# Ordering of the Scalar engine's attribute staging in PSUM after the index and cell preparation

A Trainium2 kernel in raw Bass, reviewed for correctness before it was run.

## The reference

~~~python
import numpy as np
import jax
import jax.numpy as jnp
def _softmax(x, axis=-1):
    return jax.nn.softmax(x, axis=axis)
def _gelu(x):
    return jax.nn.gelu(x, approximate=True)
def _silu(x):
    return jax.nn.silu(x)
def _sigmoid(x):
    return jax.nn.sigmoid(x)
def _layernorm(x, axis=-1, eps=1e-05):
    m = jnp.mean(x, axis=axis, keepdims=True)
    v = jnp.var(x, axis=axis, keepdims=True)
    return (x - m) / jnp.sqrt(v + eps)
def _scatter_add(tgt, idx, src, axis=0):
    return tgt.at[idx].add(src)
def _segment_sum(src, seg, n):
    return jax.ops.segment_sum(src, seg, n)
kernel_name = 'mk_gnn_preln_d2_gnn_r8_997d68'
def setup_inputs(seed: int=0):
    np.random.seed(seed)
    _w = jnp.asarray
    def _rec_inputs():
        import jax
        import jax.numpy as jnp
        _gk = jax.random.key(seed)
        x = -0.000202 + 1 * jax.random.normal(jax.random.fold_in(_gk, 1), (6250, 128), jnp.float32)
        src = jax.random.randint(jax.random.fold_in(_gk, 2), (100000,), 0, 6250, jnp.int32)
        dst = jnp.minimum((6250 * jax.random.uniform(jax.random.fold_in(_gk, 3), (100000,)) ** 2.0).astype(jnp.int32), 49999)
        _o = jnp.argsort(dst, stable=True)
        src = src[_o]
        dst = dst[_o]
        edge_attr_128 = 7.68618e-05 + 1.00005 * jax.random.normal(jax.random.fold_in(_gk, 11), (100000, 128), jnp.float32)
        return (x, src, dst, edge_attr_128)
    x, src, dst, edge_attr_128 = _rec_inputs()
    def _L0_gnn_setup():
        import jax, jax.numpy as jnp
        import numpy as np
        N_NODES = 6250
        BN_EPS = 1e-05
        def _gine_layer(x, src, dst, edge_attr, W1l, b1l, gl, bl, W2l, b2l):
            msg = jax.nn.relu(x[src] + edge_attr)
            agg = jax.ops.segment_sum(msg, dst, num_segments=N_NODES)
            h = (x + agg) @ W1l + b1l
            mu = jnp.mean(h, axis=0)
            var = jnp.mean(jnp.square(h - mu), axis=0)
            h = (h - mu) * jax.lax.rsqrt(var + BN_EPS) * gl + bl
            h = jax.nn.relu(h)
            h = jax.nn.relu(h @ W2l + b2l)
            return jax.nn.relu(h)
        key = jax.random.key(seed)
        ks = jax.random.split(key, 10)
        n, e, d, L = (N_NODES, 62500, 128, 2)
        x = jax.random.normal(ks[0], (n, d), dtype=jnp.float32)
        edge_index = jax.random.randint(ks[1], (2, e), 0, n, dtype=jnp.int64)
        edge_attr = jax.random.normal(ks[2], (e, d), dtype=jnp.float32)
        W1 = jax.random.normal(ks[3], (L, d, d), dtype=jnp.float32) * 0.05
        b1 = jax.random.normal(ks[4], (L, d), dtype=jnp.float32) * 0.02
        gamma = 1.0 + 0.1 * jax.random.normal(ks[5], (L, d), dtype=jnp.float32)
        beta = 0.1 * jax.random.normal(ks[6], (L, d), dtype=jnp.float32)
        W2 = jax.random.normal(ks[7], (L, d, d), dtype=jnp.float32) * 0.05
        b2 = jax.random.normal(ks[8], (L, d), dtype=jnp.float32) * 0.02
        return {'x': x, 'edge_index': edge_index, 'edge_attr': edge_attr, 'W1': W1, 'b1': b1, 'gamma': gamma, 'beta': beta, 'W2': W2, 'b2': b2}
    _L0_gnn_all = _L0_gnn_setup()
    _L0_gnn_in = {k: v for k, v in _L0_gnn_all.items() if k in ('W1', 'b1', 'gamma', 'beta', 'W2', 'b2')}
    del _L0_gnn_all
    def _L1_gnn_setup():
        import jax, jax.numpy as jnp
        import numpy as np
        N_NODES = 6250
        N_EDGES = 100000
        D = 128
        def _gin_conv(x, edge_index, wA, bA, wB, bB, eps):
            src, dst = (edge_index[0], edge_index[1])
            agg = jax.ops.segment_sum(x[src], dst, num_segments=x.shape[0])
            h = (1.0 + eps) * x + agg
            h = jax.nn.relu(h @ wA.T + bA) @ wB.T + bB
            return h
        key = jax.random.key(seed)
        ks = jax.random.split(key, 8)
        std = 1.0 / np.sqrt(D)
        inp = {'features': jax.random.normal(ks[0], (N_NODES, D), dtype=jnp.float32), 'edge_index': jax.random.randint(ks[1], (2, N_EDGES), 0, N_NODES, dtype=jnp.int64), 'w1a': jax.random.normal(ks[2], (D, D), dtype=jnp.float32) * std, 'b1a': jnp.zeros((D,), dtype=jnp.float32), 'w1b': jax.random.normal(ks[3], (D, D), dtype=jnp.float32) * std, 'b1b': jnp.zeros((D,), dtype=jnp.float32), 'eps1': jnp.float32(0.0), 'w2a': jax.random.normal(ks[4], (D, D), dtype=jnp.float32) * std, 'b2a': jnp.zeros((D,), dtype=jnp.float32), 'w2b': jax.random.normal(ks[5], (D, D), dtype=jnp.float32) * std, 'b2b': jnp.zeros((D,), dtype=jnp.float32), 'eps2': jnp.float32(0.0)}
        return inp
    _L1_gnn_all = _L1_gnn_setup()
    _L1_gnn_in = {k: v for k, v in _L1_gnn_all.items() if k in ('w1a', 'b1a', 'w1b', 'b1b', 'eps1', 'w2a', 'b2a', 'w2b', 'b2b', 'eps2')}
    del _L1_gnn_all
    return {'x': x, 'src': src, 'dst': dst, 'edge_attr_128': edge_attr_128, 'L0_gnn_W1': _L0_gnn_in['W1'], 'L0_gnn_b1': _L0_gnn_in['b1'], 'L0_gnn_gamma': _L0_gnn_in['gamma'], 'L0_gnn_beta': _L0_gnn_in['beta'], 'L0_gnn_W2': _L0_gnn_in['W2'], 'L0_gnn_b2': _L0_gnn_in['b2'], 'L1_gnn_w1a': _L1_gnn_in['w1a'], 'L1_gnn_b1a': _L1_gnn_in['b1a'], 'L1_gnn_w1b': _L1_gnn_in['w1b'], 'L1_gnn_b1b': _L1_gnn_in['b1b'], 'L1_gnn_eps1': _L1_gnn_in['eps1'], 'L1_gnn_w2a': _L1_gnn_in['w2a'], 'L1_gnn_b2a': _L1_gnn_in['b2a'], 'L1_gnn_w2b': _L1_gnn_in['w2b'], 'L1_gnn_b2b': _L1_gnn_in['b2b'], 'L1_gnn_eps2': _L1_gnn_in['eps2']}
def reference(x, src, dst, edge_attr_128, L0_gnn_W1, L0_gnn_b1, L0_gnn_gamma, L0_gnn_beta, L0_gnn_W2, L0_gnn_b2, L1_gnn_w1a, L1_gnn_b1a, L1_gnn_w1b, L1_gnn_b1b, L1_gnn_eps1, L1_gnn_w2a, L1_gnn_b2a, L1_gnn_w2b, L1_gnn_b2b, L1_gnn_eps2):
    import jax
    import jax.numpy as jnp
    def _L0_gnn_ref(x, edge_index, edge_attr, W1, b1, gamma, beta, W2, b2):
        import jax, jax.numpy as jnp
        import numpy as np
        N_NODES = 6250
        BN_EPS = 1e-05
        def _gine_layer(x, src, dst, edge_attr, W1l, b1l, gl, bl, W2l, b2l):
            msg = jax.nn.relu(x[src] + edge_attr)
            agg = jax.ops.segment_sum(msg, dst, num_segments=N_NODES)
            h = (x + agg) @ W1l + b1l
            mu = jnp.mean(h, axis=0)
            var = jnp.mean(jnp.square(h - mu), axis=0)
            h = (h - mu) * jax.lax.rsqrt(var + BN_EPS) * gl + bl
            h = jax.nn.relu(h)
            h = jax.nn.relu(h @ W2l + b2l)
            return jax.nn.relu(h)
        src, dst = (edge_index[0], edge_index[1])
        L = W1.shape[0]
        for l in range(L):
            x = _gine_layer(x, src, dst, edge_attr, W1[l], b1[l], gamma[l], beta[l], W2[l], b2[l])
        return x
    def _L1_gnn_ref(features, edge_index, w1a, b1a, w1b, b1b, eps1, w2a, b2a, w2b, b2b, eps2):
        import jax, jax.numpy as jnp
        import numpy as np
        N_NODES = 6250
        N_EDGES = 100000
        D = 128
        def _gin_conv(x, edge_index, wA, bA, wB, bB, eps):
            src, dst = (edge_index[0], edge_index[1])
            agg = jax.ops.segment_sum(x[src], dst, num_segments=x.shape[0])
            h = (1.0 + eps) * x + agg
            h = jax.nn.relu(h @ wA.T + bA) @ wB.T + bB
            return h
        x = jax.nn.relu(_gin_conv(features, edge_index, w1a, b1a, w1b, b1b, eps1))
        x = _gin_conv(x, edge_index, w2a, b2a, w2b, b2b, eps2)
        return x
    edge_index = jnp.stack([src, dst])
    h = jnp.maximum(_layernorm(x, axis=-1), 0.0)
    x = x + _L0_gnn_ref(h, edge_index, edge_attr_128, L0_gnn_W1, L0_gnn_b1, L0_gnn_gamma, L0_gnn_beta, L0_gnn_W2, L0_gnn_b2)
    h = jnp.maximum(_layernorm(x, axis=-1), 0.0)
    x = x + _L1_gnn_ref(h, edge_index, L1_gnn_w1a, L1_gnn_b1a, L1_gnn_w1b, L1_gnn_b1b, L1_gnn_eps1, L1_gnn_w2a, L1_gnn_b2a, L1_gnn_w2b, L1_gnn_b2b, L1_gnn_eps2)
    return x
_drawn_inputs = setup_inputs
def setup_inputs(seed=0):
    import zlib
    import numpy as np
    out = dict(_drawn_inputs(seed))
    spreads = {'L1_gnn_b1a': (0.0, 0.8),
     'L1_gnn_b1b': (0.0, 0.447),
     'L1_gnn_b2a': (0.0, 0.8),
     'L1_gnn_b2b': (0.0, 0.8)}
    factors = {'edge_attr_128': 8.0,
     'L0_gnn_b1': 8.0,
     'L0_gnn_gamma': 6.108,
     'L0_gnn_beta': 2.954,
     'L0_gnn_b2': 3.635}
    for name, (base, spread) in spreads.items():
        noise = np.random.default_rng([zlib.crc32(name.encode()), seed]).standard_normal(out[name].shape)
        drawn = base * np.exp(spread * noise) if base else spread * noise
        out[name] = jnp.asarray(drawn.astype(out[name].dtype))
    for name, factor in factors.items():
        out[name] = (out[name] * factor).astype(out[name].dtype)
    return out
~~~

## The kernel before

This version failed with a data race:

~~~text
PsumBankConflict: PSUM bank conflict (core 0): Activation WRITE(psG) and the earlier PE WRITE(psG) both use PSUM bank 3, partitions 0-31, and nothing orders them: the earlier instruction is PE instruction #106 and engine Activation is only synchronized with PE instructions through #89. Two engines may not access one 2048-byte PSUM bank within the same 32-partition quadrant at the same time, reads included and whether or not their bytes overlap (here partitions 0-127 on PE and 0-127 on Activation): the bank is one single-ported RAM per partition and the hardware does not arbitrate. On trn2 the NEFF runs to completion and NRT reports TRAINIUM_NC_ERROR_TYPE_PSUM_COLLISION (NRT_EXEC_COMPLETED_WITH_ERR, code 1004), a colliding read can return corrupted data and a colliding Activation or DVE write is mostly dropped; measured for every pairing of a PE write, an Activation read or write and a DVE read or write in one block, clean across quadrants and across banks. Order the two with a semaphore wait, or put them on different banks. (neuron-cc's scheduler fences such pairs, in a pass concourse does not run; Tile serializes the accesses to each PSUM bank.)
Prior Instruction I-20061 :  PE Matmult out=[dt.float32@psG_set+1992:[[2048, 128], [1, 8]]] in=[dt.float32@ident_set:[[128, 8], [1, 8]], dt.float32@hid_set+3968:[[6272, 8], [1, 128]]] start_tensor_calc=True stop_tensor_calc=True is_transpose=True tile_size=(32, 128) tile_position=(0, 0)  update:S[chunks_turned]++1
[cut]
~~~

Parts that the change does not touch are left out, as marked.

~~~python
from contextlib import ExitStack
from itertools import accumulate, groupby
from math import sqrt
import concourse.bass as bass
from concourse import mybir
ALU = mybir.AluOpType
ACT = mybir.ActivationFunctionType
AX_X = mybir.AxisListType.X
F32 = mybir.dt.float32
I32 = mybir.dt.int32
I16 = mybir.dt.int16
F16 = mybir.dt.float16
BF16 = mybir.dt.bfloat16
P = 128
NODES = 6250
EDGES = 100000
D = 128
EPP = 4
SUP = P * EPP
SUPERS = -(-EDGES // SUP)
TAIL_START = EDGES - SUP
OVERLAP = SUPERS * SUP - EDGES
SLOTS = 4
TURNS = SUPERS // SLOTS
HALVES = (range(0, 2), range(2, SLOTS))
WINDOWS = len(HALVES)
PAIRED = SUPERS // 2
WIN = 160
BLOCKS = -(-NODES // P)
PADDED = BLOCKS * P
ACC = PADDED + WIN
GB = 4
GROUPS = -(-BLOCKS // GB)
FIRST = P
SECOND = SUPERS - FIRST
LAST_BLOCK = NODES - (BLOCKS - 1) * P
SKIP = 34
COUNTED = SKIP * SLOTS
CHUNKS = COUNTED * EPP
CW = 40
CB = BLOCKS * CW
CBANKS = -(-CB // 512)
IOTA = CB // 2
# ... lines 44 to 56 left out
UNIT_SIZES = unit_sizes()
UNITS = len(UNIT_SIZES)
UNIT_END = list(accumulate(UNIT_SIZES))
UNIT_OF = [k for k, n in enumerate(UNIT_SIZES) for _ in range(n)]
UNIT_RUNS = []
# ... lines 62 to 64 left out
KEPT_TURNS = TURNS - SKIP
LEFT_PAIRS = KEPT_TURNS // 2
UPG = 12
KEPT = (LEFT_PAIRS + 1) * UPG
RING = 3
CELL_RING = 6
EDGE_TURNS = 2 * TURNS
LAYER_UNITS = [min(range(UNITS), key=lambda k: abs(2 * UNIT_END[k] - CHUNKS)) + 1, UNITS]
LAYER_CHUNKS = [0] + [UNIT_END[k - 1] for k in LAYER_UNITS]
COUNT_TURNS = TURNS - 2
# ... lines 75 to 83 left out
MOST_CHUNKS = max(len(turn_chunks(n)) for n in range(EDGE_TURNS))
SPLIT = [(0, 13), (13, 25), (25, 37), (37, BLOCKS)]
HALF_B = SPLIT[1][1]
PARTS = 3
LN_EPS = 1e-5
BN_EPS = 1e-5
LAYERS = 4
# ... lines 91 to 101 left out
def gnn_kernel(nc, x, src, dst, edge_attr, W1, b1, gamma, beta, W2, b2,
               w1a, b1a, w1b, b1b, eps1, w2a, b2a, w2b, b2b, eps2, out):
    with ExitStack() as ctx:
        ctx.enter_context(nc.allow_non_contiguous_dma(reason="columns of biases"))
        def sb(name, shape, dt=F32):
            return ctx.enter_context(nc.sbuf_tensor(name, shape, dt))
        def sem(name):
            return ctx.enter_context(nc.semaphore(name))
        count_store = nc.dram_tensor("count_store", [KEPT, P, CB], F16, kind="Internal").ap()
        table = nc.dram_tensor("node_table", [PADDED, D], F32, kind="Internal").ap()
# ... lines 112 to 185 left out
        psG = ctx.enter_context(nc.psum_tensor("psG", [P, 4, 512], F32))
        psA = ctx.enter_context(nc.psum_tensor("psA", [P, 4, 512], F32))
# ... lines 188 to 197 left out
        src_float = sem("src_float")
        src_cells = sem("src_cells")
        src_turned = sem("src_turned")
        src_ready = sem("src_ready")
# ... lines 202 to 211 left out
        chunks_turned = sem("chunks_turned")
        cell_shift_ready = sem("cell_shift_ready")
        cell_shift_turned = sem("cell_shift_turned")
        rounds_ready = sem("rounds_ready")
# ... lines 216 to 270 left out
        table_b = table.rearrange("(b p) d -> p b d", p=P)
        LG = GROUPS
        PARAMS = 16 * (2 * 6 + 4 + 3 + 1 + 2)
        CENTRED = (GROUPS - 4, GROUPS)
        LAG = 2
        NSPLIT = len(SPLIT)
        CHUNK_ROWS = ((0, FIRST), (1, COUNTED - FIRST))
        STAT_COLS = ((0, 0, 0, 3, 2, 0), (1, 0, 3, 1, 0, 256), (2, 1, 0, 1, 1, 256), (3, 1, 1, 3, 3, 0))
        CHUNK_COLS = (((0, 0), (3, 400)), ((2, 0), (3, 432)))
        def load_rounds(eng):
            eng.wait_ge(rounds_ready, 1)
            return eng.value_load(plan_i[0:1, 0:1], min_val=1, max_val=BLOCKS)
        def load_plan(eng):
            eng.wait_ge(plan_ready, 2)
            return (eng.value_load(plan_i[0:1, 1:2], min_val=0, max_val=SKIP),
                    eng.value_load(plan_i[0:1, 2:3], min_val=LEFT_PAIRS, max_val=TURNS // 2),
                    eng.value_load(plan_i[0:1, 3:4], min_val=0, max_val=1))
        def uses_before(layer, q, pairs):
            return (layer - 2) * (pairs + (1 - q))
        def groups_before(layer, pairs):
            return (layer - 2) * (pairs + 1)
        def pair_adds(rounds):
            return rounds * (2 * WINDOWS) + UPG
        def adds_before(layer, pairs, rounds):
            return (layer - 2) * (pairs * pair_adds(rounds) + rounds * WINDOWS + (2 * WINDOWS + UPG))
        block = ctx.enter_context(nc.Block())
        @block.sync
        def _(sp):
            def load_indices(arr, k, loaded):
                half = FIRST * SUP
                sp.dma_start(raw[:, k, :], arr[0:half].rearrange("(s e) -> s e", e=SUP)).then_inc(loaded, 16)
                sp.dma_start(raw[0:SECOND - 1, k + 1, :],
                             arr[half:half + (SECOND - 1) * SUP].rearrange("(s e) -> s e", e=SUP)).then_inc(loaded, 16)
                sp.dma_start(raw[SECOND - 1:SECOND, k + 1, :],
                             arr[TAIL_START:EDGES].rearrange("(s e) -> s e", s=1)).then_inc(loaded, 16)
            load_indices(src, 0, src_loaded)
            sp.wait_ge(pad_cleared, 1)
            for g in range(GROUPS):
                b0, nb = g * GB, len(group_blocks(g))
                if g < GROUPS - 1:
                    sp.dma_start(rows_x[:, b0:b0 + nb, :],
                                 x[b0 * P:(b0 + nb) * P, :].rearrange("(b p) d -> p b d", p=P)).then_inc(x_loaded[g], 16)
                else:
                    sp.dma_start(rows_x[0:LAST_BLOCK, b0, :], x[b0 * P:NODES, :]).then_inc(x_loaded[g], 16)
            load_indices(dst, 2, dst_loaded)
            for l in range(2):
                sp.dma_start(w_first[:, l, :], W1[l]).then_inc(params_loaded, 16)
                sp.dma_start(w_second[:, l, :], W2[l]).then_inc(params_loaded, 16)
                for dst_col, a in ((bias_first[:, l:l + 1], b1), (bias_second[:, l:l + 1], b2),
                                   (bn_gamma[:, l:l + 1], gamma), (bn_beta[:, l:l + 1], beta)):
                    sp.dma_start(dst_col, a[l:l + 1, :].rearrange("o d -> d o")).then_inc(params_loaded, 16)
            for k, a in enumerate((w1a, w1b, w2a, w2b)):
                sp.dma_start(w_rows[:, k, :], a).then_inc(params_loaded, 16)
            for dst_col, a in ((bias_first[:, 2:3], b1a), (bias_second[:, 2:3], b1b), (bias_first[:, 3:4], b2a)):
                sp.dma_start(dst_col, a.rearrange("(d o) -> d o", o=1)).then_inc(params_loaded, 16)
            sp.dma_start(bias_last[:, :], b2b.rearrange("(o d) -> o d", o=1).broadcast_to((P, D))).then_inc(params_loaded, 16)
            for k, a in enumerate((eps1, eps2)):
                sp.dma_start(eps_col[:, k:k + 1],
                             a.rearrange("(o e) -> o e", o=1).broadcast_to((P, 1))).then_inc(params_loaded, 16)
            def load_turn(n):
                k, t = n % TURNS, n % RING
                e0 = k * SLOTS * SUP
                most = SLOTS - 1
                sp.dma_start(ea[:, t, 0:most, :, :].rearrange("p u j d -> p u (j d)"),
                             edge_attr[e0:e0 + most * SUP, :].rearrange("(u p j) d -> p u (j d)", p=P, j=EPP)
                             ).then_inc(ea_loaded[t], 16)
                e1 = min(e0 + most * SUP, TAIL_START)
                sp.dma_start(ea[:, t, most, :, :].rearrange("p j d -> p (j d)"),
                             edge_attr[e1:e1 + SUP, :].rearrange("(p j) d -> p (j d)", j=EPP)
                             ).then_inc(ea_loaded[t], 16)
            def store_table(version):
                for g in range(GROUPS):
                    b0, nb = g * GB, len(group_blocks(g))
                    sp.wait_ge(rows_ready, version * LG + g + 1)
                    sp.dma_start(table_b[:, b0:b0 + nb, :], rows_h[:, b0:b0 + nb, :]).then_inc(table_written, 16)
            def edges(layer):
                for n in range(layer * TURNS, (layer + 1) * TURNS):
                    for k in turn_units(n):
                        sp.wait_ge(count_evicted, k + 1)
                        sp.dma_start(count_store[k], count_out[:, k % 2, :]).then_inc(count_stored[k % 2], 16)
                    if n + RING < EDGE_TURNS:
                        sp.wait_ge(scattered[n % 2], sp.snap(rounds * (n // 2 + 1) + 1))
                        load_turn(n + RING)
            def load_half(layer, k, h):
                group = 0 if isinstance(k, int) else sp.snap(k * use).with_bounds(min_val=0, max_val=LEFT_PAIRS)
                n = sp.snap(k + groups_before(layer, pairs) + 1)
                b = (slice(0, HALF_B * CW), slice(HALF_B * CW, CB))[h]
                sp.wait_ge(counts_used[h], n)
                sp.dma_start(counts[h][:, :, :],
                             count_store[bass.DynSlice(group * UPG, UPG), :, b].rearrange("s p c -> p s c")
                             ).then_inc(counts_loaded[h], 16)
            def load_counts(layer):
                sp.wait_ge(parts_ready, (layer - 1) * NSPLIT)
                load_half(layer, 0, 1)
                with sp.Fori(0, pairs) as k:
                    load_half(layer, k + 1, 0)
                    load_half(layer, k + 1, 1)
            load_turn(0)
            store_table(0)
            for n in range(1, RING):
                load_turn(n)
            rounds = load_rounds(sp)
            edges(0)
            store_table(1)
            edges(1)
            skipped, pairs, use = load_plan(sp)
            sp.wait_ge(cells_used, CHUNKS)
            for h in range(2):
                sp.wait_ge(count_stored[h], 16 * len(range(h, UNITS, 2)))
            load_half(2, 0, 0)
            store_table(2)
            load_counts(2)
            load_half(3, 0, 0)
            store_table(3)
            load_counts(3)
            for g in range(GROUPS):
                b0, nb = g * GB, len(group_blocks(g))
                sp.wait_ge(rows_ready, LAYERS * LG + g + 1)
                if g < GROUPS - 1:
                    sp.dma_start(out[b0 * P:(b0 + nb) * P, :].rearrange("(b p) d -> p b d", p=P),
                                 rows_h[:, b0:b0 + nb, :]).then_inc(out_written, 16)
                else:
                    sp.dma_start(out[b0 * P:NODES, :], rows_h[0:LAST_BLOCK, b0, :]).then_inc(out_written, 16)
            sp.wait_ge(out_written, 16 * GROUPS)
        @block.gpsimd
        def _(pool):
            nc.gpsimd.memset(rows_x[:, BLOCKS - 1, :], 0.0).then_inc(pad_cleared, 1)
            nc.gpsimd.memset(acc[:, PADDED:ACC], 0.0).then_inc(consts_made, 1)
            nc.gpsimd.memset(small_eps[:, :], LN_EPS).then_inc(consts_made, 1)
            nc.gpsimd.memset(ident[:, :], 0.0).then_inc(consts_made, 1)
            pool.wait_ge(consts_made, 3)
            nc.gpsimd.affine_select(out=ident[:, :], in_=ident[:, :], compare_op=ALU.not_equal, fill=1.0,
                                    base=0, pattern=[[-1, P]], channel_multiplier=1).then_inc(consts_made, 1)
            nc.gpsimd.iota(iota_c[:, :], pattern=[[1, IOTA]], base=0, channel_multiplier=0).then_inc(more_consts, 1)
            nc.gpsimd.iota(round_off[:, :], pattern=[[WIN, BLOCKS]], base=0, channel_multiplier=0,
                           allow_small_or_imprecise_dtypes=True).then_inc(more_consts, 1)
            nc.gpsimd.memset(ones_row[:, :], 1.0).then_inc(more_consts, 1)
            pool.wait_ge(src_ready, 2)
            for layer in range(2):
                pool.wait_ge(table_written, 16 * GROUPS * (layer + 1))
                for n in range(layer * TURNS, (layer + 1) * TURNS):
                    for u in range(SLOTS):
                        h = u // len(HALVES[0])
                        if n >= 2 and u == HALVES[h][0]:
                            pool.wait_ge(summed, (n - 2) * SLOTS + HALVES[h][-1] + 1)
                        for j in range(EPP):
                            s = (n % TURNS) * SLOTS + u
                            nc.gpsimd.indirect_dma_start(
                                xg[:, n % 2, u, j, :], None, table,
                                bass.IndirectOffsetOnAxis(ap=src_all[:, s, j:j + 1], axis=0),
                            ).then_inc(gathered[n % 2][u], 16)
            rounds = load_rounds(pool)
            skipped, pairs, use = load_plan(pool)
            for layer in range(2, LAYERS):
                pool.wait_ge(table_written, 16 * GROUPS * (layer + 1))
                def turn(k, q):
                    m = pool.snap(k + uses_before(layer, q, pairs))
                    pool.wait_ge(idx_ready[q], pool.snap(k + groups_before(layer, pairs) + 1))
                    pool.wait_ge(reduced[q], pool.snap(m * rounds + 1))
                    pool.sem_inc(slots_opened, 1)
                    for u in range(SLOTS):
                        for j in range(EPP):
                            nc.gpsimd.indirect_dma_start(
                                xg[:, q, u, j, :], None, table,
                                bass.IndirectOffsetOnAxis(ap=idx[:, q, u, j:j + 1], axis=0),
                            ).then_inc(row_gathered[q][u // len(HALVES[0])], 16)
                with pool.Fori(0, pairs) as k:
                    turn(k, 0)
                    turn(k, 1)
                turn(pairs, 0)
        @block.scalar
        def _(act):
            act.sem_inc(products_out, 1)
            for half in range(2):
                rows = (FIRST, SECOND)[half]
                act.wait_ge(src_turned, half + 1)
                act.copy(src_all[:, half * FIRST:half * FIRST + rows, :].rearrange("p s j -> p j s"),
                         psG[:, half, :].rearrange("p (j s) -> p j s", j=EPP)[:, :, 0:rows]).then_inc(src_ready, 1)
            def norm_rows(q, version):
                act.wait_ge(ln_var_ready, q + 1)
                act.activation(ln_rstd[:, :], ln_var[:, :], ACT.Sqrt, bias=small_eps[:, 0:1]).then_inc(ln_std_ready, 1)
                if version > 0:
                    act.wait_ge(table_written, 16 * LG * version)
                for g in range(CENTRED[q]):
                    for b in group_blocks(g):
                        last = act.activation(rows_h[:, b, :], rows_x[:, b, :], ACT.Relu, bias=ln_neg_mean[:, b:b + 1])
                    last.then_inc(centred, 1)
            def units_out(n):
                for k in turn_units(n):
                    act.wait_ge(cells_used, UNIT_END[k])
                    if k >= 2:
                        act.wait_ge(count_stored[k % 2], 16 * (k // 2))
                    act.copy(count_out[:, k % 2, :], psA[:, :, :].rearrange("p k c -> p (k c)")[:, 0:CB]
                             ).then_inc(count_evicted, 1)
            def stage_attributes(i):
                n, u = divmod(i, SLOTS)
                if u == 0:
                    act.wait_ge(ea_loaded[n % RING], 32 * (n // RING + 1))
                act.copy(ea_stage, ea[:, n % RING, u, :, :].rearrange("p j d -> p (j d)")).then_inc(ea_staged, 1)
            def edges(layer):
                act.wait_ge(cell_shift_ready, 1)
                stage_attributes(layer * TURNS * SLOTS)
                for n in range(layer * TURNS, (layer + 1) * TURNS):
                    t = n % RING
                    for slots in HALVES:
                        for u in slots:
                            i = n * SLOTS + u
                            act.wait_ge(summed, i + 1)
                            if i + 1 < (layer + 1) * TURNS * SLOTS:
                                stage_attributes(i + 1)
                        half = ea[:, t, slots[0]:slots[-1] + 1, :, :].rearrange("p u j d -> p (u j d)")
                        act.activation(half, half, ACT.Relu).then_inc(msg_ready, 1)
                    units_out(n)
            def first_indices(layer):
                if layer == 2:
                    act.wait_ge(src_ready, 2)
                    act.copy(src_all[:, SUPERS:SUPERS + SLOTS, :],
                             src_all[:, bass.DynSlice((skipped * SLOTS), SLOTS), :]).then_inc(src_ready, 1)
                    act.wait_ge(src_ready, 3)
                for q in range(2):
                    s = act.snap((skipped + q) * SLOTS).with_bounds(min_val=0, max_val=SUPERS - SLOTS)
                    act.copy(idx[:, q, :, :], src_all[:, bass.DynSlice(s, SLOTS), :]).then_inc(idx_ready[q], 1)
            def counted_edges(layer):
                def next_indices(k, q):
                    landed = act.snap((k + uses_before(layer, q, pairs) + 1) * (16 * EPP * len(HALVES[0])))
                    for h in range(WINDOWS):
                        act.wait_ge(row_gathered[q][h], landed)
                    s = act.snap((2 * k + skipped + (q + 2)) * SLOTS).with_bounds(min_val=0, max_val=SUPERS)
                    act.copy(idx[:, q, :, :], src_all[:, bass.DynSlice(s, SLOTS), :]).then_inc(idx_ready[q], 1)
                def product_out(k, adds):
                    g = act.snap(k + groups_before(layer, pairs))
                    act.wait_ge(counts_used[1], act.snap(g + 2))
                    act.wait_ge(added, act.snap(adds + 1))
                    act.copy(product[:, :, :], psA[:, 0, 0:UPG * CW].rearrange("p (s c) -> p s c", s=UPG)
                             ).then_inc(products_out, 1)
                before = act.snap(adds_before(layer, pairs, rounds) + 0 * rounds)
                product_out(0, before)
                with act.Fori(0, pairs) as k:
                    next_indices(k, 0)
                    next_indices(k, 1)
                    product_out(k + 1, act.snap(k * pair_adds(rounds) + rounds * WINDOWS + UPG + before))
            def split_features(layer):
                for c in range(NSPLIT + 1):
                    if c < NSPLIT:
                        a, b = SPLIT[c]
                        act.wait_ge(rows_ready, (layer + 1) * LG)
                        act.activation(xp[:, a:b, 0, :], rows_h[:, a:b, :], ACT.Copy,
                                       scale=use_counts[:, 0:1]).then_inc(hi_ready, 1)
                    if c > 0:
                        a, b = SPLIT[c - 1]
                        act.wait_ge(rest_ready, (layer - 2) * NSPLIT + c)
                        act.copy(xp[:, a:b, 1, :], hid_rows[:, a:b, :]).then_inc(mid_ready, 1)
            def hidden(layer, g):
                c0, w = group_cols(g)
                act.wait_ge(first_done, layer * LG + g + 1)
                bank = g % 4 if layer != 2 else g % 2
                act.activation(hid[:, c0:c0 + w], psG[:, bank, 0:w], ACT.Identity if layer < 2 else ACT.Relu,
                               bias=bias_first[:, layer:layer + 1]).then_inc(hid_ready, 1)
            def second_out(layer, g):
                c0, w = group_cols(g)
                act.wait_ge(second_done, layer * LG + g + 1)
                act.activation(acc[:, c0:c0 + w], psA[:, g % 4, 0:w], ACT.Relu,
                               bias=bias_second[:, layer:layer + 1]).then_inc(next_ready, 1)
            def rows_out(layer, g):
                b0, nb = g * GB, len(group_blocks(g))
                if g == 0:
                    act.wait_ge(table_written, 16 * LG * (1, None, 3)[layer])
                act.wait_ge(rows_turned, layer * LG + g + 1)
                bank = g % 4 if layer != 2 else 2 + g % 2
                act.copy(rows_h[:, b0:b0 + nb, :], psG[:, bank, 0:nb * P].rearrange("p (b d) -> p b d", d=D)
                         ).then_inc(rows_ready, 1)
            def mlp(layer):
                if layer < 2:
                    for g in range(GROUPS):
                        hidden(layer, g)
                    act.wait_ge(bn_var_ready, layer + 1)
                    act.activation(bn_std[:, :], bn_mv[:, 1:2], ACT.Sqrt, bias=small_eps[:, 0:1]).then_inc(bn_std_ready, 1)
                    act.wait_ge(bn_ready, layer + 1)
                    act.wait_ge(hid_ready, (layer + 1) * LG)
                behind = (LAG + 2, LAG - 1, 2 * LAG + 1, 0)[layer]
                for g in range(GROUPS + behind):
                    if g < GROUPS and layer < 2:
                        c0, w = group_cols(g)
                        act.activation(hid[:, c0:c0 + w], hid[:, c0:c0 + w], ACT.Relu, bias=bn_shift[:, 0:1],
                                       scale=bn_scale[:, 0:1]).then_inc(act_ready, 1)
                    elif g < GROUPS:
                        hidden(layer, g)
                    if g >= behind and layer != 3:
                        (second_out if layer == 1 else rows_out)(layer, g - behind)
            act.wait_ge(consts_made, 4)
            norm_rows(0, 0)
            for g in range(GROUPS):
                c0, w = group_cols(g)
                act.wait_ge(cols_turned, g + 1)
                act.copy(acc[:, c0:c0 + w], psG[:, g % 4, 0:w]).then_inc(cols_ready, 1)
            act.wait_ge(weights_turned, 1)
            for k in range(4):
                dst_w = (w_first, w_second)[k % 2]
                act.copy(dst_w[:, 2 + k // 2, :], psG[:, 1, k * P:(k + 1) * P]).then_inc(weights_ready, 1)
            act.wait_ge(params_loaded, PARAMS)
            for layer in range(LAYERS):
                if layer < 2:
                    edges(layer)
                else:
                    if layer == 2:
                        rounds = load_rounds(act)
                        skipped, pairs, use = load_plan(act)
                    first_indices(layer)
                    split_features(layer)
                    counted_edges(layer)
                mlp(layer)
                if layer == 1:
                    norm_rows(1, 2)
        @block.vector
        def _(dve):
            steps = [0]
            def link(ins):
                steps[0] += 1
                ins.then_inc(vec, 1)
                dve.wait_ge(vec, steps[0])
            dve.sem_inc(added, 1)
            halves = ((0, FIRST), (1, SECOND))
            dve.wait_ge(src_loaded, 48)
            for h, rows in halves:
                nc.vector.tensor_copy(flt[0:rows, h, :], raw[0:rows, h, :]).then_inc(src_float, 1)
            def stats_of(g):
                for b in group_blocks(g):
                    last = nc.vector.bn_stats(ln_stats[:, b, :], rows_x[:, b, :])
                return last
            def norm_rows(q):
                mean = lambda k: ln_stats[:, :, 3 * k + 1]
                sq = lambda k: ln_stats[:, :, 3 * k + 2]
                nc.vector.tensor_tensor(ln_tmp[:, 0, :], mean(0), mean(1), ALU.add)
                nc.vector.tensor_tensor(ln_tmp[:, 1, :], mean(0), mean(1), ALU.subtract)
                link(nc.vector.tensor_tensor(ln_tmp[:, 2, :], sq(0), sq(1), ALU.add))
                nc.vector.tensor_scalar(ln_neg_mean[:, :], ln_tmp[:, 0, :], -0.5, None, ALU.mult)
                link(nc.vector.scalar_tensor_tensor(out=ln_var[:, :], in0=ln_tmp[:, 1, :], scalar=0.25,
                                                    in1=ln_tmp[:, 1, :], op0=ALU.mult, op1=ALU.mult))
                nc.vector.scalar_tensor_tensor(out=ln_var[:, :], in0=ln_tmp[:, 2, :], scalar=1.0 / D,
                                               in1=ln_var[:, :], op0=ALU.mult, op1=ALU.add).then_inc(ln_var_ready, 1)
                for g in range(CENTRED[q], GROUPS):
                    for b in group_blocks(g):
                        last = nc.vector.tensor_scalar(rows_h[:, b, :], rows_x[:, b, :], ln_neg_mean[:, b:b + 1], 0.0,
                                                       ALU.add, ALU.max)
                    if g == GROUPS - 1:
                        link(last)
                dve.wait_ge(ln_std_ready, q + 1)
                link(nc.vector.reciprocal(ln_rstd[:, :], ln_rstd[:, :]))
                for g in range(GROUPS + LAG):
                    if g < GROUPS:
                        b0, nb = g * GB, len(group_blocks(g))
                        if g < CENTRED[q]:
                            dve.wait_ge(centred, q * CENTRED[0] + g + 1)
                        nc.vector.tensor_tensor(rows_h[:, b0:b0 + nb, :], rows_h[:, b0:b0 + nb, :],
                                                ln_rstd[:, b0:b0 + nb].unsqueeze(2).broadcast_to((P, nb, D)),
                                                ALU.mult).then_inc(rows_ready, 1)
                    if q == 1 and g >= LAG:
                        c0, w = group_cols(g - LAG)
                        dve.wait_ge(cols_turned, LG + g - LAG + 1)
                        nc.vector.tensor_scalar(acc[:, c0:c0 + w], psG[:, (g - LAG) % 4, 0:w], one_eps[:, 0:1], None,
                                                ALU.mult).then_inc(cols_ready, 1)
            def window_add(window, first, width):
                cols = acc[:, bass.DynSlice(first, width)]
                return nc.vector.tensor_tensor(cols, cols, window, ALU.add)
            def set_iota():
                words = IOTA // 2
                link(nc.vector.tensor_scalar(iota_bank.bitcast(I32)[:, 0:words], iota_c.bitcast(I32)[:, 0:words], 0, None,
                                             ALU.bitwise_or))
            def clear_windows(layer):
                if layer == 0:
                    dve.wait_ge(weights_ready, 4)
                dve.wait_ge(rows_ready, (layer + 1) * LG)
                nc.vector.memset(psG[:, 0:2, :], 0.0).then_inc(windows_cleared, 1)
                nc.vector.memset(first_i[:, :, :], 0).then_inc(windows_cleared, 1)
                dve.wait_ge(windows_cleared, 2 * (layer + 1))
                set_iota()
            def add_windows(q, uses, adds):
                dve.wait_ge(scattered[q], dve.snap(uses + 1))
                dve.wait_ge(firsts_set[q], dve.snap(uses + 1))
                dve.sem_inc(windows_opened, 1)
                for h in range(WINDOWS):
                    first = dve.value_load(first_i[0:1, q, h:h + 1], min_val=0, max_val=NODES)
                    dve.wait_ge(window_added, dve.snap(adds + h + 1))
                    window_add(psG[:, q, h * WIN:(h + 1) * WIN], first, WIN).then_inc(window_added, 1)
            def edge_windows(layer, n):
                q, super0 = n % 2, (n % TURNS) * SLOTS
                pair0 = super0 // 2
                with dve.Fori(0, rounds) as r:
                    uses = dve.snap(rounds * (n // 2) + r)
                    adds = dve.snap((rounds * n + r) * WINDOWS + layer * 2 * WINDOWS)
                    add_windows(q, uses, adds)
                    nc.vector.tensor_scalar(first_i[:, q, :], pair_f[:, pair0:pair0 + WINDOWS],
                                            round_off[0:1, bass.DynSlice(r, 1)], float(NODES),
                                            ALU.add, ALU.min).then_inc(firsts_set[q], 1)
                    loc = loc_all[:, super0:super0 + SLOTS, :].rearrange("p s j -> p (s j)")
                    nc.vector.scalar_tensor_tensor(
                        out=hot[:, q, :, :, :].rearrange("p u j w -> p (u j) w"),
                        in0=loc.unsqueeze(2).broadcast_to((P, SLOTS * EPP, WIN)),
                        scalar=round_off[:, bass.DynSlice(r, 1)],
                        in1=iota_bank[:, 0:WIN].unsqueeze(1).broadcast_to((P, SLOTS * EPP, WIN)),
                        op0=ALU.subtract, op1=ALU.is_equal).then_inc(hot_set[q], 1)
# ... lines 672 to 883 left out
            nc.vector.tensor_tensor(cell_shift_f.rearrange("o (s j) -> o s j", j=EPP),
                                    base_f[:, 0:COUNTED].unsqueeze(2).broadcast_to((1, COUNTED, EPP)),
                                    cell_shift_f.rearrange("o (s j) -> o s j", j=EPP), ALU.subtract).then_inc(cell_shift_ready, 1)
            link(nc.vector.tensor_reduce(plan_f[:, 2:3], unit_f[:, 2, :], AX_X, ALU.max))
            nc.vector.tensor_scalar(plan_f[:, 3:4], plan_f[:, 2:3], float(CW), None, ALU.is_lt).then_inc(flag_ready, 1)
# ... lines 889 to 896 left out
            for h, rows in CHUNK_ROWS:
                bank, at = CHUNK_COLS[0][h]
                nc.vector.tensor_copy(src_c[:, h * FIRST:h * FIRST + rows, :].rearrange("p s j -> p j s"),
                                      psG[:, bank, at:at + EPP * rows].rearrange("p (j s) -> p j s", j=EPP)).then_inc(src_cells, 1)
            dve.wait_ge(src_cells, 2)
            nc.vector.tensor_scalar(src_hi, src_c, P.bit_length() - 1, None, ALU.arith_shift_right).then_inc(src_cells, 1)
            nc.vector.tensor_scalar(src_c, src_c, P - 1, None, ALU.bitwise_and).then_inc(src_cells, 1)
            dve.wait_ge(src_cells, 4)
            nc.vector.tensor_copy(src_lo_all[:, :].rearrange("p (s j) -> p s j", j=EPP), src_c)
            for h, rows in CHUNK_ROWS:
                bank, at = CHUNK_COLS[1][h]
                part = slice(h * FIRST, h * FIRST + rows)
                nc.vector.scalar_tensor_tensor(
                    out=cell_all[:, :].rearrange("p (s j) -> p j s", j=EPP)[:, :, part],
                    in0=src_hi.rearrange("p s j -> p j s")[:, :, part], scalar=float(CW),
                    in1=psG[:, bank, at:at + EPP * rows].rearrange("p (j s) -> p j s", j=EPP),
                    op0=ALU.mult, op1=ALU.add).then_inc(src_cells, 1)
            dve.wait_ge(src_cells, 6)
            dve.wait_ge(cell_shift_turned, 2)
            for bank in range(2):
                part = slice(bank * 512, min(CHUNKS, (bank + 1) * 512))
                nc.vector.tensor_tensor(cell_all[:, part], cell_all[:, part], psA[:, bank, 0:part.stop - part.start],
                                        ALU.add).then_inc(src_cells, 1)
            dve.wait_ge(src_cells, 8)
            dve.wait_ge(shift_turned, 1)
            link(nc.vector.tensor_tensor(loc_all[:, :, :], loc_all[:, :, :],
# ... lines 923 to 951 left out
        def _(pe):
# ... lines 953 to 1132 left out
            for k in range(2):
# ... lines 1134 to 1138 left out
                last.then_inc(chunks_turned, 1)
            pe.wait_ge(cell_shift_ready, 1)
            for bank in range(2):
                part = slice(bank * 512, min(CHUNKS, (bank + 1) * 512))
# ... lines 1143 to 1158 left out
_INS = ['x', 'src', 'dst', 'edge_attr_128', 'L0_gnn_W1', 'L0_gnn_b1', 'L0_gnn_gamma', 'L0_gnn_beta', 'L0_gnn_W2',
        'L0_gnn_b2', 'L1_gnn_w1a', 'L1_gnn_b1a', 'L1_gnn_w1b', 'L1_gnn_b1b', 'L1_gnn_eps1', 'L1_gnn_w2a',
        'L1_gnn_b2a', 'L1_gnn_w2b', 'L1_gnn_b2b', 'L1_gnn_eps2']
def kernel(**inputs):
# ... lines 1163 to 1168 left out
    for name in _INS:
        a = _np.ascontiguousarray(_np.atleast_1d(_np.asarray(inputs[name])))
        arrays[f"in_{name}_dram"] = a
        args.append(nc.dram_tensor(f"in_{name}_dram", a.shape, _mybir.dt.from_np(a.dtype), kind="ExternalInput").ap())
    out = nc.dram_tensor("out_dram", (NODES, D), F32, kind="ExternalOutput").ap()
# ... lines 1174 to 1177 left out
~~~

## The change

The edge loops of the first two layers stage each super's edge attributes into one full PSUM bank with a ScalarE copy. That bank also serves the start-up phase, where TensorE turns chunk indices into it and VectorE reads them back to build the cell numbers. The change makes ScalarE's edge loop start only after VectorE has finished the whole cell preparation, counted by `src_cells`. The staging copy is then ordered behind both the TensorE writes and the VectorE reads of the bank.

~~~diff
--- before.py
+++ after.py
@@ -467,9 +467,9 @@
                 if u == 0:
                     act.wait_ge(ea_loaded[n % RING], 32 * (n // RING + 1))
                 act.copy(ea_stage, ea[:, n % RING, u, :, :].rearrange("p j d -> p (j d)")).then_inc(ea_staged, 1)
             def edges(layer):
-                act.wait_ge(cell_shift_ready, 1)
+                act.wait_ge(src_cells, 8)
                 stage_attributes(layer * TURNS * SLOTS)
                 for n in range(layer * TURNS, (layer + 1) * TURNS):
                     t = n % RING
                     for slots in HALVES:
~~~

## The check

The check is the build for the chip, then a run in the instruction-level simulator with its race detector on. The run must end, and the outputs must be finite and agree with the reference within bounds. The ways it can end:

A. it passes
B. a data race: two accesses to the same memory (SBUF, PSUM or DRAM) that nothing orders, a PSUM bank conflict among them
C. a semaphore race: a wait that different increments can meet, or an increment or clear that is not ordered with a wait and can change what the wait sees
D. deadlock or hang: instructions wait on each other for ever, whether the build finds the cycle, the simulator stops, or the run times out
E. NaN or inf turns up in an output or on the way
F. wrong values: finite, but they differ from the reference by more than the check allows
G. a read of memory that was never written or still holds another tile's data, or an access out of bounds
H. the build refuses the kernel: no space, an operand or instruction that the hardware rules do not allow, or a check of the builder such as low-precision accumulation
I. the chip stops the program with an error

## The review, before the run

**The reported conflict.** The PE write sits at element 1992 of a 2048-element `psG` row. That is bank 3, column 456, which equals 432 + 3·8. It is therefore the last transpose of `CHUNK_COLS[1][1] = (3, 432)`, with 8 rows and `j = 3`, and it carries `chunks_turned`. The colliding ScalarE write is `act.copy(ea_stage, ...)`, 512 fp32 wide, so it fills a bank. The old wait, `cell_shift_ready`, is raised by VectorE before it consumes the chunks, so it ordered nothing with PE #106.

**What the new wait covers.** All visible `src_cells` increments are on VectorE:
- 2 from the `src_c` copies, which read banks 0 and 3;
- 2 from `src_hi` and the mask;
- 2 from the `cell_all` products, which read banks 2 and 3 (columns 432 to 463);
- 2 from the `psA` additions.

The total is 8, so `act.wait_ge(src_cells, 8)` needs every one of them. VectorE cannot use the turned chunks correctly without a wait that covers the transposes; `chunks_turned` is the signal for them, and the wait for it likely lies in the cut lines 889–896. With it, PE #106 → VectorE → ScalarE is ordered, and so are VectorE's own bank-3 reads. A value of 6 would already cover `psG`; 8 is stricter.

**Semaphore race.** One engine increments `src_cells`, in order, and nothing shown clears it. The layer-1 call finds the wait already met, as it did with the old semaphore. Safe.

**Deadlock.** VectorE needs `chunks_turned` and `cell_shift_turned` from PE to reach 8. PE's second wait is `cell_shift_ready`, raised earlier by VectorE. ScalarE's own contributions (`src_ready`, `ln_std_ready`, `centred`, `cols_ready`, `weights_ready`) all precede `edges(0)`. PE edge work needs `hot`, which needs the shifted `loc_all`, and VectorE computes that after `cell_shift_turned`. PE therefore cannot have edge work ahead of the cell shift. SP's first loads and `store_table(0)` do not depend on `edges(0)` in ScalarE. No cycle found.

**Reuse of the staging bank in the loop.** `stage_attributes(i + 1)` follows `act.wait_ge(summed, i + 1)`, so one buffer is enough. `ea_loaded` waits for 32 per use, matching two 16-count DMAs per turn. At layer 1, ScalarE has itself waited for every `rows_turned` before reusing the bank. These lines are unchanged.

**Neighbouring banks.** `clear_windows(0)` waits for `weights_ready` 4 before clearing banks 0 and 1. Bank 1 held the turned weights that ScalarE read. The cell shift takes `psA` banks 0 and 1 (544 columns = 512 + 32), which the staging copy does not touch.

**Least trusted place.** Right after `dve.wait_ge(src_cells, 8)`, VectorE waits for `shift_turned` and adds a PSUM operand to `loc_all`; the operand's line is cut. ScalarE is released at the same moment to write bank 3. If the shift lies in `psG` bank 3, this is another bank conflict, because the Trainium skill's PSUM page counts any two engines on one bank and quadrant, even at disjoint columns. The chunk pieces start at column 400, which suggests something else occupied the low columns of bank 3. Against that, the companion cell shift sits in `psA`, and the old wait placed the staging even earlier than this read. `psA` bank 2 or 3 is the likelier home, but no visible line closes the question.

**The rest.** The earlier version stopped before its first edge turn, so the counting, both count-based layers and the output had not been exercised in that run. Their visible counts hold together: `count_stored` waits for 16·(k // 2) on alternating semaphores, and `products_out` is primed by one. The change alters no value, shape or dtype, so a numeric failure would have to be older than this edit.

Chances: A 0.63, B 0.23, C 0.02, D 0.04, E 0.01, F 0.04, G 0.01, H 0.01, I 0.01.

Forecast: A

## The result

The version failed with a data race.

~~~text
RaceCondition: Single-core race (core 0)
WRITE(psG) without proper synchronization with prior op READ(psG) which is Activation instruction #414, but this WRITE is only synchronized with Activation instructions through #411.
Prior Instruction I-7073 : ACT TensorCopy wait:S[rows_turned]>=12 out=[dt.float32@rows_h_set+5632:[[6272, 128], [1, 512]]] in=[dt.float32@psG_set+1536:[[2048, 128], [1, 512]]]  update:S[rows_ready]++1
Current Instruction I-7078 : ACT TensorCopy wait:S[ea_loaded1]>=544 out=[dt.float32@psG_set+1536:[[2048, 128], [1, 512]]] in=[dt.float32@xp_room_set+3648:[[9408, 128], [1, 512]]]  update:S[ea_staged]++1
~~~

## The repair

A later version passed the same check. Against the failing version:

~~~diff
--- before.py
+++ after.py
@@ -462,19 +462,19 @@
                         act.wait_ge(count_stored[k % 2], 16 * (k // 2))
                     act.copy(count_out[:, k % 2, :], psA[:, :, :].rearrange("p k c -> p (k c)")[:, 0:CB]
                              ).then_inc(count_evicted, 1)
             def stage_attributes(i):
                 n, u = divmod(i, SLOTS)
                 if u == 0:
                     act.wait_ge(ea_loaded[n % RING], 32 * (n // RING + 1))
                 act.copy(ea_stage, ea[:, n % RING, u, :, :].rearrange("p j d -> p (j d)")).then_inc(ea_staged, 1)
             def edges(layer):
-                act.wait_ge(src_cells, 8)
+                act.wait_ge(windows_cleared, 2 * (layer + 1))
                 stage_attributes(layer * TURNS * SLOTS)
                 for n in range(layer * TURNS, (layer + 1) * TURNS):
                     t = n % RING
                     for slots in HALVES:
                         for u in slots:
                             i = n * SLOTS + u
                             act.wait_ge(summed, i + 1)
                             if i + 1 < (layer + 1) * TURNS * SLOTS:
                                 stage_attributes(i + 1)
~~~

## Why

**Which instructions collide.** The later write waits for `ea_loaded1` at 544. In `stage_attributes` the threshold is `32 * (n // RING + 1)`, and 544 = 32·17. `SUPERS` is 196, so `TURNS` is 49. Turn n = 49 gives 49 % 3 = 1 and 49 // 3 = 16, so this is the first staging copy of layer 1: the call `stage_attributes(layer * TURNS * SLOTS)` directly after the changed wait. Its output starts at element 1536, which is column 0 of `psG` bank 3.

The prior read waits for `rows_turned` at 12. `BLOCKS` is 49 and `GROUPS` is 13, so `layer * LG + g + 1` = 12 means layer 0, g = 11. `rows_out` takes `bank = g % 4`, which is 3. It reads all 512 columns of the same bank and raises `rows_ready` when it completes.

**Why nothing orders them.** Both instructions are on ScalarE. The checker does not accept program order on ScalarE for such copies. ScalarE must observe a semaphore that follows the completion of the earlier read, or execute an explicit drain. `act.wait_ge(rows_turned, ...)` comes from TensorE and holds before the read starts, so it says nothing about its end. The changed wait, `src_cells` ≥ 8, is a start-up count with the same value in both layers. At layer 1 it has long been met and carries no news of layer 0's last reads.

The message's "through #411" fits this. At the end of layer 0's `mlp` the tail of the loop issues `rows_out` for g = 9, 10, 11 and 12 back to back, after g = 8. If #414 is g = 11, then #411 is g = 8. The copy for g = 12 uses bank 0, as g = 8 did. TensorE had to see g = 8's read finish before refilling that bank, and ScalarE learned of it through `rows_turned` ≥ 13. The TensorE lines are cut, so this last link is inferred.

**The older version.** `cell_shift_ready` ≥ 1 is also a one-time value, so by the code the same gap existed there. That run stopped at the first-layer conflict and never reached this point. The edit removed the first conflict: the failing run passed layer 0 and went on to layer 1. It left the second in place.

**The repair.** The one changed line, `act.wait_ge(windows_cleared, 2 * (layer + 1))`, is the whole repair. In `clear_windows(1)` VectorE first executes `dve.wait_ge(rows_ready, (layer + 1) * LG)`, which is 26. That total is 13 increments from `norm_rows(0)` on VectorE plus 13 from layer 0's `rows_out`, so it needs every copy, g = 11 included. Only then do the two memsets raise `windows_cleared` from 2 to 4.

The chain is: read of bank 3 completes, `rows_ready`, VectorE, `windows_cleared`, ScalarE, staging write. That is a real ordering and does not merely quiet the tool.

At layer 0 the same line must also cover the start-up use of bank 3, which `src_cells` ≥ 8 covered before. It does so if VectorE reaches `clear_windows(0)` after its reads of that bank have ended. The call site is cut, but the repaired version passed.

**Not settled.** A direct `act.wait_ge(rows_ready, ...)` beside the old wait might also serve (not run).

## On a chip

Harm on a chip is doubtful and not run. The engine pages call the ScalarE queue strict FIFO and put the overlap of back-to-back ACTIVATEs at about 93 ns, and the g = 12 copy stands between the read and the write. No page measures a same-engine write after a read, though the Trainium skill's page "VectorE: DVE Perf Modes" does report unsafe same-engine read-after-write without a semaphore.

## The review in hindsight

The review forecast A and gave B 0.23. The step that failed is "At layer 1, ScalarE has itself waited for every `rows_turned` before reusing the bank. These lines are unchanged." It took the wait that precedes each ScalarE read as proof that the read had ended.

The completion signal is `rows_ready`, and no visible ScalarE wait on it stands between layer 0's `rows_out` and layer 1's staging. `bank = g % 4` with 13 groups puts g = 11 in bank 3, the bank the review itself had assigned to `ea_stage`.

The line "The layer-1 call finds the wait already met" stated the decisive fact but used it only to rule out a semaphore race. A wait for a count that ScalarE had already observed orders nothing new.

The "least trusted place" looked at the shift operand in layer 0. The run got past that point without a report. The analysis of the old conflict and of the `src_cells` total of 8 agrees with the run.

## What to carry to other kernels

When a wait guards a buffer in code that is called once per layer, evaluate its threshold at every call: a constant count that the same engine already waited for in the first call, on a semaphore not cleared since, orders nothing new in the second. List the buffer's last users before each call separately, because they may differ from call to call, as start-up transposes and the previous layer's copies did here. The engine's own earlier instructions belong in that list; a wait on the producer before a read does not show that the read has finished; look for a wait on a semaphore that follows the read's completion, directly or through another engine, or for an explicit drain.
